# A change to a kernel

A Trainium2 kernel in raw Bass. Each change is traced through the code before it is run; then its result is given, and at the end why.

## The inputs

The reference program's inputs, by name, type and shape:

~~~text
x: float32 [50000, 128]
src: int32 [25000]
dst: int32 [25000]
edge_attr_32: float32 [25000, 32]
node_vec: float32 [50000]
L0_gnn_mW1: float32 [290, 128]
L0_gnn_mb1: float32 [128]
L0_gnn_mW2: float32 [128, 128]
L0_gnn_mb2: float32 [128]
L0_gnn_uW1: float32 [257, 128]
L0_gnn_ub1: float32 [128]
L0_gnn_uW2: float32 [128, 128]
L0_gnn_ub2: float32 [128]
L0_gnn_ln_gamma: float32 [128]
L0_gnn_ln_beta: float32 [128]
~~~

## The kernel

This version passes the check below. Parts that the changes do not touch are left out, as marked.

~~~python
from contextlib import ExitStack
import concourse.bass as bass
from concourse import mybir
P = 128
H = 128
EDGE_DIM = 32
NODES = 50000
EDGES = 25000
EPS = 1e-5
E_TILES = 4
E_STEP = E_TILES * P
EDGE_STEPS = -(-EDGES // E_STEP)
EDGES_PAD = EDGE_STEPS * E_STEP
EDGE_PAIRS = -(-EDGE_STEPS // 2)
EDGE_COLS = EDGES_PAD // P
N_TILES = 8
# ... lines 17 to 19 left out
NODE_BLOCKS = NODE_STEPS * N_TILES
# ... lines 21 to 23 left out
MSG_ROW = H + 1
WINDOW = 112
SEARCH = 256
# ... lines 27 to 30 left out
MSG_ROWS = EDGES_PAD + P
# ... lines 32 to 36 left out
RING = 4
NODE_LAG = 4
# ... lines 39 to 47 left out
WHOLE, EDGES_ONLY, NODES_ONLY = "whole", "edges", "nodes"
def wait(eng, semaphore, count):
    if isinstance(count, int) and count <= 0:
        return
    eng.wait_ge(semaphore, count)
def wait_apart(eng, semaphore, count, passed):
    if isinstance(count, int) and count <= 0:
        return
    eng.wait_ge(semaphore, count)
    eng.sem_inc(passed, 1)
class Step:
    def __init__(self, n, phase, quarter):
        self.n = n
        self.slot = phase % RING
        self.fills4 = quarter + phase // RING
        self.half = phase % 2
        self.fills2 = 2 * quarter + phase // 2
    def pair(self):
        return self.fills2
class Iteration:
    def __init__(self, mode, phase, quarter):
        self.mode = mode
# ... lines 70 to 78 left out
    def edge(self, shift):
        return self._step(shift, EDGE_STEPS, self.edges)
    def node(self, shift):
        return self._step(shift - self.lag, NODE_STEPS, self.nodes)
# ... lines 83 to 92 left out
    def begins_nodes(self):
        return isinstance(self.n, int) and self.n == (BEFORE_FLAG if self.mode == WHOLE else 0)
    def stats_before(self):
        return self.n + (EDGE_STEPS - 1 if self.mode == NODES_ONLY else 0)
PIPELINES = {WHOLE: (9, 45, NODE_STEPS + NODE_LAG + 2),
             EDGES_ONLY: (8, 44, EDGE_STEPS + 3),
             NODES_ONLY: (8, 48, NODE_STEPS + RING + 2)}
def run_pipeline(eng, mode, body, begin=0):
    first, last, total = PIPELINES[mode]
# ... lines 102 to 108 left out
def gnn_layer(nc, rows, x_steps, ends, dst_all, dst_seen, attr, node_vec, mW1, mb1, mW2, mb2, uW1, ub1, uW2, ub2,
# ... lines 110 to 116 left out
    coord_v = node_vec.rearrange("(s o j p) -> s o j p", o=1, j=N_TILES, p=P)
    msgs = nc.dram_tensor("msgs", (MSG_ROWS, MSG_ROW), f32, kind="Internal").ap()
    msgs_v = msgs[0:EDGES_PAD, :].rearrange("(s p t) f -> s p t f", p=P, t=E_TILES)
# ... lines 120 to 124 left out
    with ctx:
        def sb(name, shape, dt=f32):
            return ctx.enter_context(nc.sbuf_tensor(name, shape, dt))
        def pb(name, shape, dt=f32):
            return ctx.enter_context(nc.psum_tensor(name, shape, dt))
        def sem(name):
            return ctx.enter_context(nc.semaphore(name))
        const = sb("const_sb", [P, C_COLS])
        ident, lower = const[:, C_IDENT:C_IDENT + P], const[:, C_LOWER:C_LOWER + P]
        bound = const[0:LANES, C_BOUND:C_BOUND + PER_LANE + 1]
        search_from = const[0:LANES, C_SEARCH:C_SEARCH + PER_LANE + 1]
        dummy_row = const[:, C_DUMMY:C_DUMMY + 1]
        w_src, w_dst, w_feat = sb("w_src", [P, H]), sb("w_dst", [P, H]), sb("w_feat", [FEAT, H])
# ... lines 138 to 143 stand in the diff
        bias_rows, ones_bf = sb("bias_rows", [P, E_TILES, H], bf16), sb("ones_bf", [P, P], bf16)
        gamma_row, beta_row = sb("gamma_row", [P, 1, H]), sb("beta_row", [P, 1, H])
        b2_col, b2_cols, node_bias = sb("b2_col", [P, 1]), sb("b2_cols", [P, P]), sb("node_bias", [P, 1])
        seen, ones = sb("seen", [LANES, SEEN], i32), sb("ones", [LANES, 2 * SEARCH])
# ... lines 148 to 152 left out
        first_edge = sb("first_edge", [1, NODE_BLOCKS], i32)
        end_idx = [sb(f"end_idx{b}", [P, 2, E_TILES, 2], i32) for b in range(RING // 2)]
        ends_in = [sb(f"ends_in{b}", [P, 2, E_TILES, ROW]) for b in range(RING)]
        ends_norm = [sb(f"ends_norm{b}", [P, 2 * E_TILES, H]) for b in range(2)]
# ... lines 157 to 160 left out
        msg = [sb(f"msg{b}", [P, E_TILES, MSG_ROW]) for b in range(RING)]
# ... lines 162 to 165 left out
        msg_in = [sb(f"msg_in{b}", [P, N_TILES, MSG_ROW]) for b in range(2)]
        iota = sb("iota_sb", [P, N_TILES, P])
        match = [sb(f"match{b}", [P, N_TILES, P]) for b in range(2)]
# ... lines 169 to 189 left out
        sp_passed, pool_passed = sem("sp_passed"), sem("pool_passed")
        seen_loaded, consts_loaded, fold_loaded = sem("seen_loaded"), sem("consts_loaded"), sem("fold_loaded")
        weights_loaded, late_loaded, coord_rows_loaded = sem("weights_loaded"), sem("late_loaded"), sem("coord_rows_loaded")
        zeros_made, tail_cleared = sem("zeros_made"), sem("tail_cleared")
        search_ops, first_ready = sem("search_ops"), sem("first_ready")
        worst_ready, worst_turned = sem("worst_ready"), sem("worst_turned")
        first_stored, first_loaded, flag_known = sem("first_stored"), sem("first_loaded"), sem("flag_known")
        biases_spread, weights_multiplied, weights_copied = sem("biases_spread"), sem("weights_multiplied"), sem("weights_copied")
        node_bias_ready = sem("node_bias_ready")
        edge_loaded = [sem(f"edge_loaded{b}") for b in range(RING // 2)]
        attr_loaded = [sem(f"attr_loaded{b}") for b in range(RING // 2)]
        coords_moved = [sem(f"coords_moved{b}") for b in range(RING)]
        coords_turned, coords_copied = sem("coords_turned"), sem("coords_copied")
        bias_ops, bias_split = sem("bias_ops"), sem("bias_split")
        gathered = [sem(f"gathered{b}") for b in range(RING)]
# ... lines 205 to 211 stand in the diff
        hidden_e_summed, hidden_e_ready = sem("hidden_e_summed"), sem("hidden_e_ready")
        msg_summed, msg_ready = sem("msg_summed"), sem("msg_ready")
        x_beta_low_ready, x_beta_high_ready, x_norm_ready = sem("x_beta_low_ready"), sem("x_beta_high_ready"), sem("x_norm_ready")
        x_transposed, x_copied = sem("x_transposed"), sem("x_copied")
        match_ready, iota_loaded = sem("match_ready"), sem("iota_loaded")
        hidden_n_summed, hidden_n_ready = sem("hidden_n_summed"), sem("hidden_n_ready")
        update_summed, centred_ready, out_ready = sem("update_summed"), sem("centred_ready"), sem("out_ready")
        y_mean_ready, half_out = sem("y_mean_ready"), sem("half_out")
        ends_stats, x_stats, y_stats = sem("ends_stats"), sem("x_stats"), sem("y_stats")
        stat_ops, rstd_ready = sem("stat_ops"), sem("rstd_ready")
        table_cleared, lone_loaded, lone_equal_ready = sem("table_cleared"), sem("lone_loaded"), sem("lone_equal_ready")
        lone_repeats_ready, lone_row_ready = sem("lone_repeats_ready"), sem("lone_row_ready")
        lone_summed, lone_sums_ready, lone_scattered = sem("lone_summed"), sem("lone_sums_ready"), sem("lone_scattered")
        no_messages = sem("no_messages")
        agg_loaded = [sem(f"agg_loaded{b}") for b in range(2)]
        block = ctx.enter_context(nc.Block())
        def load_flag(eng):
# ... lines 229 to 237 stand in the diff
            with eng.Else():
                run_pipeline(eng, EDGES_ONLY, body, BEFORE_FLAG)
                if scatter:
                    scatter()
                run_pipeline(eng, NODES_ONLY, body)
        @block.sync
        def _(sp):
            def load_edges(s):
                b = s.slot
                for past in (b, b + 1):
                    wait_apart(sp, gathered[past], s.fills4 * 32 * E_TILES, sp_passed)
                wait_apart(sp, dst_copied, s.n - RING + 2, sp_passed)
                sp.dma_start(end_idx[b // 2][:, :, :, :].rearrange("p s t c -> p (s t c)"), ends_v[s.pair()]).then_inc(edge_loaded[b // 2], 16)
            def load_attr(s):
                b = s.slot
                wait_apart(sp, hidden_e_summed, s.n - RING + 2, sp_passed)
                sp.dma_start(feat_t[b // 2][0:EDGE_DIM, :, :].rearrange("f s e -> f (s e)"), attr_v[s.pair()]).then_inc(attr_loaded[b // 2], 16)
            def move_coords(s):
                b = s.slot
                wait_apart(sp, coords_copied, s.n + 1, sp_passed)
                wait_apart(sp, hidden_e_summed, s.n - RING + 1, sp_passed)
                for side in range(2):
                    sp.dma_start(feat_t[b // 2][EDGE_DIM + side:EDGE_DIM + side + 1, b % 2, :].rearrange("o (t p) -> o t p", p=P),
                                 coords[b][side * E_TILES:(side + 1) * E_TILES, :]).then_inc(coords_moved[b], 16)
            def load_nodes(k):
                b = k.slot
                wait_apart(sp, x_norm_ready, k.n - RING + 1, sp_passed)
                wait_apart(sp, x_beta_low_ready, k.n - RING + 1, sp_passed)
                wait_apart(sp, x_beta_high_ready, k.n - RING + 1, sp_passed)
                sp.dma_start(x_in[b][:, :, :], x_v[k.n]).then_inc(x_loaded[b], 16)
            def store_nodes(k):
                wait_apart(sp, out_ready, k.n + 1, sp_passed)
                if isinstance(k.n, int) and k.n == NODE_STEPS - 1:
                    tail = slice(N_TILES // 2, N_TILES)
                    sp.dma_start(out_v[k.n][:, tail, :], y_out[k.half][:, tail, :]).then_inc(stored[k.half], 16)
# ... lines 273 to 315 stand in the diff
                    store_nodes(done)
            def scatter():
                sp.wait_ge(first_loaded, 16)
                sp.wait_ge(tail_cleared, 16)
                for b in range(RING):
                    sp.wait_ge(msg_stored[b], 16 * len(range(b, EDGE_STEPS, RING)))
                with sp.Fori(0, TABLE_STEPS) as s:
                    sp.dma_start(table_clear[s], zeros[:, :, :]).then_inc(table_cleared, 16)
                with sp.Fori(0, EDGE_COLS) as i:
                    sp.wait_ge(lone_scattered, 16 * i)
                    sp.dma_start(lone_msg[:, :], msgs[bass.ds(P * i, P), :]).then_inc(lone_loaded, 16)
                    sp.dma_start(lone_own[:, :], dst_all.rearrange("(i p o) -> i p o", p=P, o=1)[i]).then_inc(lone_loaded, 16)
                    sp.dma_start(lone_dst[:, :], dst_all.rearrange("(i p) -> i p", p=P)[bass.ds(i, 1), :].broadcast_to([P, P])).then_inc(lone_loaded, 16)
            load_edges(Step(0, 0, 0))
# ... lines 330 to 332 left out
            sp.dma_start(msgs[EDGES_PAD:MSG_ROWS, :], zeros[:, 0:2, :].rearrange("p a b -> p (a b)")[:, 0:MSG_ROW]).then_inc(tail_cleared, 16)
# ... lines 334 to 336 left out
            sp.dma_start(first_edge[:, :], first_dram.rearrange("(o a) b -> o (a b)", o=1)).then_inc(first_loaded, 16)
            run_steps(sp, body, scatter)
# ... lines 339 to 341 left out
        def _(pool):
            nc.gpsimd.memset(zeros[:, :, :], 0.0).then_inc(zeros_made, 1)
            def gather(s, t, side, dst):
                nc.gpsimd.indirect_dma_start(
                    out=dst, out_offset=None, in_=rows,
                    in_offset=bass.IndirectOffsetOnAxis(ap=end_idx[s.slot // 2][:, s.slot % 2, t, side:side + 1], axis=0),
                ).then_inc(gathered[s.slot], 16)
            def body(it):
                new, later = it.edge(0), it.node(2)
                if new:
                    wait_apart(pool, edge_loaded[new.slot // 2], (new.fills4 + 1) * 16, pool_passed)
                    wait_apart(pool, ends_norm_ready, new.n - RING + 1, pool_passed)
                    wait_apart(pool, coords_turned, new.n - RING + 1, pool_passed)
                    for t in range(E_TILES):
                        gather(new, t, 0, ends_in[new.slot][:, 0, t, :])
                        gather(new, t, 1, ends_in[new.slot][:, 1, t, :])
                if later and it.node(0):
                    pool.wait_ge(x_loaded[later.slot], 16 * (later.fills4 + 1))
# ... lines 360 to 366 stand in the diff
                pool.wait_ge(table_cleared, 16 * TABLE_STEPS)
                with pool.Fori(0, EDGE_COLS) as i:
                    wait_apart(pool, lone_row_ready, i + 1, pool_passed)
                    wait_apart(pool, lone_sums_ready, i + 1, pool_passed)
                    nc.gpsimd.indirect_dma_start(
                        out=table, out_offset=bass.IndirectOffsetOnAxis(ap=lone_row[:, 0:1], axis=0),
                        in_=lone_sums[:, :], in_offset=None, compute_op=ALU.add,
                    ).then_inc(lone_scattered, 16)
            for dst, source in (
                    (gamma_row[:, 0, :], gamma.rearrange("(o n) -> o n", o=1).broadcast_to([P, H])),
                    (beta_row[:, 0, :], beta.rearrange("(o n) -> o n", o=1).broadcast_to([P, H]))):
                pool.dma_start(dst, source).then_inc(late_loaded, 16)
            pool.dma_start(iota[:, :, :].rearrange("p j m -> p (j m)"), iota_row.rearrange("(o n) -> o n", o=1).broadcast_to([P, N_STEP])).then_inc(iota_loaded, 16)
            run_steps(pool, body, scatter)
        @block.tensor
        def _(pe):
            def cols(t):
                return slice(t * P, (t + 1) * P)
# ... lines 385 to 387 left out
            pe.wait_ge(fold_loaded, 16 * N_FOLD)
# ... lines 389 to 397 left out
            pe.wait_ge(bias_split, 1)
            def body(it):
                near, k, own, e = it.node(1), it.node(0), it.edge(-1), it.edge(-2)
                def begin_messages():
                    if not e:
                        return
                    pe.wait_ge(ends_copied, e.n + 1)
                    wait(pe, msg_ready, e.n)
                    nc.tensor.matmul(ps_e[:, :], w_src[:, :], ends_t[:, 0:E_STEP], start=True, stop=False)
                    nc.tensor.matmul(ps_e[:, :], w_dst[:, :], ends_t[:, E_STEP:], start=False, stop=False)
                    pe.wait_ge(attr_loaded[e.slot // 2], (e.fills4 + 1) * 16)
                    pe.wait_ge(coords_moved[e.slot], (e.fills4 + 1) * 32)
                    nc.tensor.matmul(ps_e[:, :], w_feat[:, :], feat_t[e.slot // 2][:, e.slot % 2, :], start=False, stop=True).then_inc(hidden_e_summed, 1)
                def turn_coords():
                    if not own:
                        return
                    pe.wait_ge(gathered[own.slot], (own.fills4 + 1) * 32 * E_TILES)
                    wait(pe, coords_copied, own.n)
                    nc.tensor.transpose(ps_f[0:COORDS, 0:P], ends_in[own.slot][:, :, :, H].rearrange("p s t -> p (s t)"), ident).then_inc(coords_turned, 1)
                def turn_nodes(edges_copied):
# ... lines 418 to 420 left out
                    wait(pe, x_copied, near.n)
                    wait(pe, ends_copied, edges_copied)
                    for j in range(N_TILES):
                        last = nc.tensor.transpose(ps_t[:, cols(j)], x_norm[near.half][:, j, :], ident)
                    last.then_inc(x_transposed, 1)
                def end_messages():
# ... lines 427 to 429 left out
                    nc.tensor.matmul(ps_e[:, :], ones_bf[:, :], bias_rows[:, :, :].rearrange("p t h -> p (t h)"), start=True, stop=False)
                    for t in range(E_TILES):
                        last = nc.tensor.matmul(ps_e[:, cols(t)], hidden_e[:, cols(t)], w_fold[:, :], start=False, stop=t == E_TILES - 1)
                    last.then_inc(msg_summed, 1)
                def turn_ends(nodes_copied):
                    if not own:
                        return
                    pe.wait_ge(ends_norm_ready, own.n + 1)
                    wait(pe, ends_copied, own.n)
                    wait(pe, x_copied, nodes_copied)
# ... lines 440 to 452 stand in the diff
                pe.wait_ge(coord_loaded[k.half], 16 * (k.fills2 + 1))
                if isinstance(k.n, int) and k.n == 0:
                    pe.wait_ge(coord_rows_loaded, 32)
                if it.mode == NODES_ONLY:
                    pe.wait_ge(agg_loaded[k.half], 16 * (k.fills2 + 1))
                for half in range(2):
                    tiles = range(half * E_TILES, (half + 1) * E_TILES)
                    bank = slice(half * E_STEP, (half + 1) * E_STEP)
                    wait(pe, hidden_n_ready, 2 * k.n - 1 + half)
                    nc.tensor.matmul(ps_hid[:, bank], w_node[:, :], h_t[k.half][:, bank], start=True, stop=False)
                    pe.wait_ge(match_ready, 2 * k.n + 1 + half)
                    for j in tiles:
                        last = nc.tensor.matmul(ps_hid[:, cols(j)], msg_in[k.half][0:WINDOW + 1, j, 0:H], match[k.half][0:WINDOW + 1, j, :],
                                                start=False, stop=j == tiles[-1] and it.mode == WHOLE)
                        if it.mode == NODES_ONLY:
                            last = nc.tensor.matmul(ps_hid[:, cols(j)], agg_in[k.half][:, j, :], ident, is_transpose=True,
                                                    start=False, stop=j == tiles[-1])
                    last.then_inc(hidden_n_summed, 1)
                turn_ends(it.nodes_upto(1))
                for half in range(2):
                    wait(pe, centred_ready, 2 * k.n - 1 + half)
                    pe.wait_ge(hidden_n_ready, 2 * k.n + 1 + half)
                    tiles = range(half * E_TILES, (half + 1) * E_TILES)
                    for j in tiles:
                        nc.tensor.matmul(ps_upd[:, cols(j)], hidden_n[:, cols(j)], w_out[:, :], start=j == tiles[0], stop=False)
                    for j in tiles:
                        last = nc.tensor.matmul(ps_upd[:, cols(j)], h_t[k.half][:, cols(j)], ident, is_transpose=True,
                                                start=False, stop=j == tiles[-1])
                    last.then_inc(update_summed, 1)
            def scatter():
# ... lines 483 to 486 left out
            run_steps(pe, body, scatter)
        @block.scalar
        def _(act):
            for dst, source in (
                    (w_msg[:, :], mW2), (w_agg[:, :], uW1[H:2 * H, :]), (w_node[:, :], uW1[0:H, :]),
                    (mb2_col[:, :], mb2.rearrange("(p o) -> p o", o=1)),
                    (b2_col[:, :], ub2.rearrange("(p o) -> p o", o=1)),
                    (ub1_col[:, :], ub1.rearrange("(p o) -> p o", o=1))):
                act.dma_start(dst, source).then_inc(fold_loaded, 16)
            for dst, source in (
                    (w_src[:, :], mW1[0:H, :]), (w_dst[:, :], mW1[H:2 * H, :]),
                    (w_feat[:, :], mW1[2 * H:2 * H + FEAT, :]),
                    (mb1_col[:, :], mb1.rearrange("(p o) -> p o", o=1)), (w_out[:, :], uW2)):
                act.dma_start(dst, source).then_inc(weights_loaded, 16)
# ... lines 501 to 506 stand in the diff
            nc.scalar.activation(w_fold[:, :], ps_hid[:, 0:P], ACT.Copy)
            nc.scalar.activation(fold_bias[:, 0, :], ps_hid[:, E_STEP:E_STEP + P], ACT.Copy).then_inc(weights_copied, 1)
            act.wait_ge(node_bias_ready, 1)
            act.wait_ge(weights_loaded, 16 * N_WEIGHTS)
            def body(it):
                later, near, k, own, e = it.node(2), it.node(1), it.node(0), it.edge(-1), it.edge(-2)
                was = (it.phase - 1) % RING
                def norm(dst, source, c, function=ACT.Identity):
                    return nc.scalar.activation(dst, source, function, bias=minus[was][:, c:c + 1], scale=rstd[was][:, c:c + 1])
                def activate_edges():
                    if not e:
                        return
                    act.wait_ge(hidden_e_summed, e.n + 1)
                    wait(act, msg_summed, e.n)
                    nc.scalar.activation(hidden_e[:, :], ps_e[:, :], ACT.Silu, bias=mb1_col[:, :]).then_inc(hidden_e_ready, 1)
                def copy_coords():
                    if not own:
                        return
                    act.wait_ge(coords_turned, own.n + 1)
                    wait(act, hidden_e_summed, own.n - RING + 1)
                    nc.scalar.activation(coords[own.slot][:, :], ps_f[0:COORDS, 0:P], ACT.Copy).then_inc(coords_copied, 1)
                def copy_nodes():
# ... lines 529 to 531 left out
                    wait(act, update_summed, 2 * near.n - 2)
                    nc.scalar.activation(h_t[near.half][:, :], ps_t[:, :], ACT.Identity, bias=b2_col[:, :]).then_inc(x_copied, 1)
                def evict_messages():
# ... lines 535 to 537 left out
                    wait(act, msg_stored[e.slot], 16 * e.fills4)
                    nc.scalar.activation(msg[e.slot][:, :, 0:H], ps_e[:, :].rearrange("p (t h) -> p t h", t=E_TILES), ACT.Copy).then_inc(msg_ready, 1)
                def norm_ends():
                    if not own:
                        return
                    act.wait_ge(edge_loaded[own.slot // 2], (own.fills4 + 1) * 16)
                    wait(act, msg_stored[own.slot], 16 * own.fills4)
                    nc.scalar.activation(msg[own.slot][:, :, H:H + 1], end_idx[own.slot // 2][:, own.slot % 2, :, 1:2], ACT.Copy).then_inc(dst_copied, 1)
                    act.wait_ge(rstd_ready, 2 * it.stats_before())
                    act.wait_ge(gathered[own.slot], (own.fills4 + 1) * 32 * E_TILES)
                    wait(act, ends_transposed, own.n - 1)
                    for t in range(E_TILES):
                        norm(ends_norm[own.half][:, t, :], ends_in[own.slot][:, 0, t, 0:H], t)
                        last = norm(ends_norm[own.half][:, E_TILES + t, :], ends_in[own.slot][:, 1, t, 0:H], E_TILES + t)
                    last.then_inc(ends_norm_ready, 1)
                def copy_ends():
                    if not own:
                        return
                    act.wait_ge(ends_transposed, own.n + 1)
                    wait(act, hidden_e_summed, own.n)
                    nc.scalar.activation(ends_t[:, :], ps_t[:, :], ACT.Relu).then_inc(ends_copied, 1)
                def norm_nodes():
                    if not later:
                        return
                    act.wait_ge(rstd_ready, 2 * it.stats_before())
                    act.wait_ge(x_loaded[later.slot], 16 * (later.fills4 + 1))
                    wait(act, x_transposed, later.n - 1)
                    for j in range(N_TILES):
# ... lines 566 to 574 stand in the diff
                    norm_nodes()
                    return
                activate_edges()
                copy_coords()
                copy_nodes()
                evict_messages()
                norm_ends()
                for half in range(2):
                    bank = slice(half * E_STEP, (half + 1) * E_STEP)
                    act.wait_ge(hidden_n_summed, 2 * k.n + 1 + half)
                    wait(act, update_summed, 2 * k.n - 1 + half)
                    nc.scalar.activation(hidden_n[:, bank], ps_hid[:, bank], ACT.Silu, bias=node_bias[:, :]).then_inc(hidden_n_ready, 1)
                copy_ends()
                norm_nodes()
            run_steps(act, body)
        STAT_OPS = 10
        BIAS_AT = 32
        HALF = N_TILES // 2
        X_AT = 2 * E_TILES
        Y_AT = X_AT + N_TILES
        @block.vector
        def _(dve):
            V = nc.vector
# ... lines 598 to 602 left out
            for g in range(PER_LANE + 1):
                at = g * (LANE_EDGES // PER_LANE)
                last = V.scalar_tensor_tensor(is_below[:, g, :], seen[:, at:at + 2 * SEARCH], bound[:, g:g + 1], ones[:, :],
                                              ALU.is_lt, ALU.mult, accum_out=below[:, g:g + 1])
            V.tensor_tensor(step_down[:, :], seen[:, SEARCH:SEARCH + LANE_EDGES], seen[:, SEARCH + 1:SEARCH + LANE_EDGES + 1],
                            ALU.subtract).then_inc(search_ops, 1)
# ... lines 609 to 615 left out
            V.tensor_tensor(held[:, :], first_f[:, 1:PER_LANE + 1], first_f[:, 0:PER_LANE], ALU.subtract)
# ... lines 617 to 622 left out
            V.tensor_scalar(wrong[:, 3:4], limits[:, 2:3], -float(WINDOW), None, ALU.add).then_inc(search_ops, 1)
            dve.wait_ge(search_ops, 7)
            V.tensor_reduce(worst[0:LANES, :], wrong[:, :], AX.X, ALU.max).then_inc(worst_ready, 1)
            dve.wait_ge(fold_loaded, 16 * N_FOLD)
            V.tensor_copy(mb2_cols[:, :], mb2_col[:, :].broadcast_to([P, P]))
            V.tensor_copy(b2_cols[:, :], b2_col[:, :].broadcast_to([P, P])).then_inc(biases_spread, 1)
            dve.wait_ge(worst_turned, 1)
            V.tensor_reduce(worst_all[:, :], ps_t[0:1, E_STEP:E_STEP + P], AX.X, ALU.max).then_inc(search_ops, 1)
            dve.wait_ge(search_ops, 8)
            V.tensor_scalar(sorted_near[:, :], worst_all[:, :], 0.0, None, ALU.is_le).then_inc(flag_known, 1)
# ... lines 633 to 654 stand in the diff
                b, was = it.phase % RING, (it.phase - 1) % RING
                def centre(j):
                    if not prev:
                        return
                    if j == 0:
                        dve.wait_ge(y_mean_ready, 2 * prev.n + 2)
                        wait(dve, out_ready, prev.n)
                        if isinstance(prev.n, int) and prev.n == 0:
                            dve.wait_ge(late_loaded, 16 * N_LATE)
                    last = V.scalar_tensor_tensor(centred[:, j, :], ps_upd[:, j * P:(j + 1) * P], y_mean[:, j:j + 1], gamma_row[:, 0, :],
                                                  ALU.subtract, ALU.mult)
                    if j % HALF == HALF - 1:
                        last.then_inc(centred_ready, 1)
# ... lines 668 to 676 stand in the diff
                    tiles = slice(half * HALF, (half + 1) * HALF)
                    V.scalar_tensor_tensor(match[k.half][0:WINDOW, tiles, :], iota[0:WINDOW, tiles, :],
                                           const[0:WINDOW, bass.ds(C_BASE + N_TILES * k.n, 1)],
                                           msg_in[k.half][0:WINDOW, tiles, H:H + 1].broadcast_to([WINDOW, HALF, P]),
                                           ALU.add, ALU.is_equal).then_inc(match_ready, 1)
                def finish(j):
                    if not done:
                        return
                    if j == 0:
                        dve.wait_ge(centred_ready, 2 * done.n + 2)
                        dve.wait_ge(rstd_ready, 2 * it.stats_before())
                        dve.wait_ge(x_beta_low_ready, done.n + 1)
                        dve.wait_ge(x_beta_high_ready, done.n + 1)
                        wait(dve, stored[done.half], 16 * done.fills2)
                    last = V.scalar_tensor_tensor(y_out[done.half][:, j, :], centred[:, j, :], rstd[was][:, Y_AT + j:Y_AT + j + 1],
                                                  x_beta[done.slot][:, j, :], ALU.mult, ALU.add)
                    if j == HALF - 1 and isinstance(done.n, int) and done.n == NODE_STEPS - 1:
                        last.then_inc(half_out, 1)
                    if j == N_TILES - 1:
                        last.then_inc(out_ready, 1)
                def add_beta():
                    if not later:
                        return
                    wait(dve, out_ready, later.n - RING + 1)
                    if isinstance(later.n, int) and later.n == 0:
                        dve.wait_ge(late_loaded, 16 * N_LATE)
                    if not k:
                        V.tensor_tensor(x_beta[later.slot][:, 0:POOL_TILES, :], x_in[later.slot][:, 0:POOL_TILES, :],
                                        beta_row[:, :, :].broadcast_to([P, POOL_TILES, H]), ALU.add).then_inc(x_beta_low_ready, 1)
                    V.tensor_tensor(x_beta[later.slot][:, POOL_TILES:, :], x_in[later.slot][:, POOL_TILES:, :],
                                    beta_row[:, :, :].broadcast_to([P, N_TILES - POOL_TILES, H]), ALU.add).then_inc(x_beta_high_ready, 1)
                def x_stat(n, j):
                    if not n:
                        return
                    if j == 0:
                        dve.wait_ge(x_loaded[n.slot], 16 * (n.fills4 + 1))
                    last = V.bn_stats(stats[:, X_AT + j, :], x_in[n.slot][:, j, :])
                    if j == N_TILES - 1:
                        last.then_inc(x_stats, 1)
                def y_stat(j):
                    if not prev:
                        return
                    if j % HALF == 0:
                        dve.wait_ge(update_summed, 2 * prev.n + 1 + j // HALF)
                    last = V.bn_stats(stats[:, Y_AT + j, :], ps_upd[:, j * P:(j + 1) * P])
                    if j == N_TILES - 1:
                        last.then_inc(y_stats, 1)
# ... lines 724 to 734 left out
                def between(j):
                    if late:
                        centre(j)
                    else:
                        x_stat(ahead, j)
# ... lines 740 to 747 left out
                else:
                    for j in range(N_TILES):
                        y_stat(j)
                        finish(j)
                    sum_means()
                    match_nodes(0)
                    halve_means()
# ... lines 755 to 769 stand in the diff
                    add_beta()
                    return
                base = it.stats_before() * STAT_OPS
                lo = 0 if new else X_AT if nxt else Y_AT
                hi = Y_AT + N_TILES if prev else Y_AT if nxt else X_AT
                at = slice(lo, hi)
                if new:
                    dve.wait_ge(ends_stats, new.n + 1)
                if nxt:
                    dve.wait_ge(x_stats, nxt.n + 1)
                wait(dve, rstd_ready, 2 * it.stats_before())
                V.tensor_tensor(s_sub[:, at], stats[:, at, 1], stats[:, at, 4], ALU.subtract).then_inc(stat_ops, 1)
# ... lines 782 to 811 left out
                wait(dve, ends_norm_ready, it.edges_upto(-RING))
                wait(dve, x_norm_ready, it.nodes_upto(-1))
                V.scalar_tensor_tensor(rstd[b][:, at], root_q[:, at], ROOT_B[1], root_r[:, at], ALU.add, ALU.mult).then_inc(rstd_ready, 1)
                dve.wait_ge(rstd_ready, 2 * it.stats_before() + 1)
                V.scalar_tensor_tensor(minus[b][:, at], s_add[:, at], -0.5, rstd[b][:, at], ALU.mult, ALU.mult).then_inc(rstd_ready, 1)
            def scatter():
                V.memset(msg_in[0][0:WINDOW, :, :], 0.0)
                V.memset(msg_in[1][0:WINDOW, :, :], 0.0).then_inc(no_messages, 1)
                with dve.Fori(0, EDGE_COLS) as i:
# ... lines 821 to 823 left out
                    dve.wait_ge(lone_equal_ready, i + 1)
                    V.tensor_scalar(lone_repeats[:, :], lone_upto[:, :], -1.0, float(DUMMY + P), ALU.add, ALU.mult).then_inc(lone_repeats_ready, 1)
                    dve.wait_ge(lone_repeats_ready, i + 1)
                    V.scalar_tensor_tensor(lone_row[:, :], lone_repeats[:, :], dummy_row, lone_own[:, :], ALU.min, ALU.max).then_inc(lone_row_ready, 1)
# ... lines 828 to 834 stand in the diff
    import concourse.bacc as bacc
    from concourse.bass_utils import run_bass_kernel_spmd
    x, node_vec, src, dst, attr = (np.asarray(a) for a in (x, node_vec, src, dst, edge_attr_32))
    vec = np.zeros(NODES_PAD, node_vec.dtype)
# ... lines 839 to 848 left out
    ends = ends.reshape(EDGE_PAIRS, 2, P, 2 * E_TILES).transpose(0, 2, 1, 3).reshape(EDGE_PAIRS * P, 4 * E_TILES)
# ... lines 850 to 857 left out
    attr_pad = attr_pad.reshape(EDGE_PAIRS, 2, P, E_TILES, EDGE_DIM).transpose(0, 4, 1, 3, 2).reshape(EDGE_PAIRS * EDGE_DIM, 2 * E_STEP)
# ... lines 859 to 879 left out
~~~

## The check

Each version is built for the chip and then run in the instruction-level simulator with its race detector on. The run must end, and the outputs must be finite and agree with the reference within bounds. A version can fail by a data race, a semaphore race, a deadlock, NaN or inf, wrong values, a read of memory that it has not written, or a refusal by the build. The simulator fills memory that was never written with NaN and refuses most reads of bytes that still belong to an earlier tile.

## Change 1, to the kernel above

~~~diff
--- before.py
+++ after.py
@@ -138,6 +138,7 @@
         w_node, w_agg, w_msg, w_msg_t = sb("w_node", [P, H]), sb("w_agg", [P, H]), sb("w_msg", [P, H]), sb("w_msg_t", [P, H])
         w_fold, w_out = sb("w_fold", [P, H]), sb("w_out", [P, H])
         mb1_col, ub1_col, mb2_col = (sb(n, [P, 1]) for n in ("mb1_col", "ub1_col", "mb2_col"))
+        spare = sb("spare", [P, 1])
         mb2_cols, fold_bias = sb("mb2_cols", [P, P]), sb("fold_bias", [P, 1, H])
         bias_rest = [sb(f"bias_rest{b}", [P, 1, H]) for b in range(2)]
         bias_part = [sb(f"bias_part{b}", [P, 1, H], bf16) for b in range(3)]
@@ -205,7 +206,7 @@
         msg_stored = [sem(f"msg_stored{b}") for b in range(RING)]
         x_loaded = [sem(f"x_loaded{b}") for b in range(RING)]
         coord_loaded = [sem(f"coord_loaded{b}") for b in range(2)]
-        msg_loaded = [sem(f"msg_loaded{b}") for b in range(2)]
+        msg_loaded = [[sem(f"msg_loaded{b}{h}") for h in range(2)] for b in range(2)]
         stored = [sem(f"stored{b}") for b in range(2)]
         dst_copied, ends_norm_ready = sem("dst_copied"), sem("ends_norm_ready")
         ends_transposed, ends_copied = sem("ends_transposed"), sem("ends_copied")
@@ -229,9 +230,11 @@
             eng.wait_ge(flag_known, 1)
             return eng.value_load(sorted_near[0:1, 0:1], min_val=0, max_val=1)
         N_FOLD, N_WEIGHTS, N_LATE = 6, 5, 2
-        def run_steps(eng, body, scatter=None):
+        def run_steps(eng, body, scatter=None, after_first=None):
             for n in range(BEFORE_FLAG):
                 body(Iteration(EDGES_ONLY, n, 0))
+            if after_first:
+                after_first()
             flag = load_flag(eng)
             with eng.If(flag > 0):
                 run_pipeline(eng, WHOLE, body, BEFORE_FLAG)
@@ -273,43 +276,68 @@
                 else:
                     sp.dma_start(out_v[k.n], y_out[k.half][:, :, :]).then_inc(stored[k.half], 16)
             def body(it):
-                soon, done, e = it.node(1), it.node(-2), it.edge(-2)
-                if soon and it.mode == WHOLE:
+                soon, k, done, e, own = it.node(1), it.node(0), it.node(-2), it.edge(-2), it.edge(-1)
+                def load_ahead():
+                    if further := it.node(5):
+                        if it.begins_nodes():
+                            for n in range(further.n):
+                                load_nodes(Step(n, n, 0))
+                        load_nodes(further)
+                def load_pairs():
+                    if (s := it.edge(2)) and s.slot % 2 == 0:
+                        load_edges(s)
+                    if (s := it.edge(0)) and s.slot % 2 == 0:
+                        load_attr(s)
+                def store_messages():
+                    if not e:
+                        return
+                    wait_apart(sp, dst_copied, e.n + 1, sp_passed)
+                    wait_apart(sp, msg_ready, e.n + 1, sp_passed)
+                    sp.dma_start(msgs_v[e.n], msg[e.slot][:, :, :]).then_inc(msg_stored[e.slot], 16)
+                def load_row():
+                    if not soon:
+                        return
+                    wait_apart(sp, hidden_n_summed, 2 * soon.n - 2, sp_passed)
+                    sp.dma_start(match[soon.half][WINDOW:WINDOW + 1, :, :], coord_v[soon.n]).then_inc(coord_loaded[soon.half], 16)
+                def find_windows():
+                    if not soon or it.mode != WHOLE:
+                        return None
                     if isinstance(soon.n, int) and soon.n == 0:
                         sp.wait_ge(first_loaded, 16)
                         sp.wait_ge(tail_cleared, 16)
                         sp.wait_ge(msg_stored[0], 16)
-                    firsts = [sp.value_load(first_edge[0:1, bass.ds(N_TILES * soon.n + j, 1)]) for j in range(N_TILES)]
-                if k := it.node(5):
-                    if it.begins_nodes():
-                        for n in range(k.n):
-                            load_nodes(Step(n, n, 0))
-                    load_nodes(k)
-                if e:
-                    wait_apart(sp, dst_copied, e.n + 1, sp_passed)
-                    wait_apart(sp, msg_ready, e.n + 1, sp_passed)
-                    sp.dma_start(msgs_v[e.n], msg[e.slot][:, :, :]).then_inc(msg_stored[e.slot], 16)
-                if s := it.edge(-1):
-                    move_coords(s)
-                if (s := it.edge(2)) and s.slot % 2 == 0:
-                    load_edges(s)
-                if (s := it.edge(0)) and s.slot % 2 == 0:
-                    load_attr(s)
-                if soon:
-                    wait_apart(sp, hidden_n_summed, 2 * soon.n - 2, sp_passed)
-                    sp.dma_start(match[soon.half][WINDOW:WINDOW + 1, :, :], coord_v[soon.n]).then_inc(coord_loaded[soon.half], 16)
-                if done and e:
-                    store_nodes(done)
-                if soon and it.mode == WHOLE:
-                    if past := it.edge(2 - NODE_LAG):
-                        wait_apart(sp, msg_stored[past.slot], 16 * (past.fills4 + 1), sp_passed)
-                    for j in range(N_TILES):
-                        sp.dma_start(msg_in[soon.half][0:WINDOW, j, :], msgs[bass.ds(firsts[j], WINDOW), :]).then_inc(msg_loaded[soon.half], 16)
-                elif soon:
+                    return [sp.value_load(first_edge[0:1, bass.ds(N_TILES * soon.n + j, 1)]) for j in range(N_TILES)]
+                def load_windows(firsts):
+                    if not soon:
+                        return
+                    if it.mode == WHOLE:
+                        if past := it.edge(2 - NODE_LAG):
+                            wait_apart(sp, msg_stored[past.slot], 16 * (past.fills4 + 1), sp_passed)
+                        for j in range(N_TILES):
+                            sp.dma_start(msg_in[soon.half][0:WINDOW, j, :], msgs[bass.ds(firsts[j], WINDOW), :]).then_inc(
+                                msg_loaded[soon.half][2 * j // N_TILES], 16)
+                        return
                     if isinstance(soon.n, int) and soon.n == 0:
                         sp.wait_ge(lone_scattered, 16 * EDGE_COLS)
                     sp.dma_start(agg_in[soon.half][:, :, :], table_v[soon.n]).then_inc(agg_loaded[soon.half], 16)
-                if done and not e:
+                if not k:
+                    load_ahead()
+                    if own:
+                        move_coords(own)
+                    load_pairs()
+                    firsts = find_windows()
+                    store_messages()
+                    load_row()
+                    load_windows(firsts)
+                else:
+                    if own:
+                        move_coords(own)
+                    store_messages()
+                    load_row()
+                    load_windows(find_windows())
+                    load_ahead()
+                    load_pairs()
+                if done:
                     if isinstance(done.n, int) and done.n == NODE_STEPS - 1:
                         sp.wait_ge(half_out, 1)
                         sp.dma_start(out_v[done.n][:, 0:N_TILES // 2, :], y_out[done.half][:, 0:N_TILES // 2, :]).then_inc(stored[done.half], 16)
@@ -360,7 +388,10 @@
                     if isinstance(later.n, int) and later.n == 2:
                         pool.wait_ge(late_loaded, 16 * N_LATE)
                     wait(pool, out_ready, later.n - RING + 1)
-                    wait(pool, match_ready, 2 * later.n - 2)
+                    if isinstance(later.n, int) and later.n == 2:
+                        pool.wait_ge(x_beta_low_ready, 2)
+                    else:
+                        wait(pool, match_ready, 2 * later.n - 2)
                     nc.gpsimd.tensor_tensor(x_beta[later.slot][:, 0:POOL_TILES, :], x_in[later.slot][:, 0:POOL_TILES, :],
                                             beta_row[:, :, :].broadcast_to([P, POOL_TILES, H]), ALU.add).then_inc(x_beta_low_ready, 1)
             def scatter():
@@ -440,13 +471,15 @@
                     for t in range(2 * E_TILES):
                         last = nc.tensor.transpose(ps_t[:, cols(t)], ends_norm[own.half][:, t, :], ident)
                     last.then_inc(ends_transposed, 1)
-                begin_messages()
-                turn_coords()
                 if not k:
+                    turn_coords()
+                    begin_messages()
                     turn_ends(it.nodes_upto(0))
                     end_messages()
                     turn_nodes(it.edges_upto(-1))
                     return
+                begin_messages()
+                turn_coords()
                 turn_nodes(it.edges_upto(-2))
                 end_messages()
                 pe.wait_ge(x_copied, k.n + 1)
@@ -501,6 +534,8 @@
             for b in range(2):
                 act.dma_start(msg_in[b][WINDOW:WINDOW + 1, :, 0:H],
                               uW1[2 * H:2 * H + 1, :].rearrange("(o j) n -> o j n", j=1).broadcast_to([1, N_TILES, H])).then_inc(coord_rows_loaded, 16)
+            act.wait_ge(fold_loaded, 16 * N_FOLD)
+            nc.scalar.activation(spare[:, :], mb2_col[:, :], ACT.Silu)
             act.wait_ge(weights_multiplied, 1)
             nc.scalar.activation(w_msg_t[:, :], ps_t[:, 0:P], ACT.Copy).then_inc(weights_copied, 1)
             act.wait_ge(weights_multiplied, 2)
@@ -566,9 +601,9 @@
                         last = norm(x_norm[later.half][:, j, :], x_in[later.slot][:, j, :], 2 * E_TILES + j, ACT.Relu)
                     last.then_inc(x_norm_ready, 1)
                 if not k:
+                    copy_coords()
+                    activate_edges()
                     norm_ends()
-                    activate_edges()
-                    copy_coords()
                     copy_ends()
                     evict_messages()
                     copy_nodes()
@@ -633,22 +668,23 @@
             dve.wait_ge(weights_multiplied, 2)
             V.tensor_tensor(node_bias[:, :], ub1_col[:, :], ps_upd[:, 0:1], ALU.subtract).then_inc(node_bias_ready, 1)
             dve.wait_ge(weights_copied, 2)
-            V.memset(ones_bf[:, :], 1.0)
-            V.memset(bias_rows[:, :, :], 0.0)
-            V.tensor_copy(bias_part[0][:, :, :], fold_bias[:, :, :]).then_inc(bias_ops, 1)
-            dve.wait_ge(bias_ops, 1)
-            V.tensor_tensor(bias_rest[0][:, :, :], fold_bias[:, :, :], bias_part[0][:, :, :], ALU.subtract).then_inc(bias_ops, 1)
-            dve.wait_ge(bias_ops, 2)
-            V.tensor_copy(bias_part[1][:, :, :], bias_rest[0][:, :, :]).then_inc(bias_ops, 1)
-            dve.wait_ge(bias_ops, 3)
-            V.tensor_tensor(bias_rest[1][:, :, :], bias_rest[0][:, :, :], bias_part[1][:, :, :], ALU.subtract).then_inc(bias_ops, 1)
-            dve.wait_ge(bias_ops, 4)
-            V.tensor_copy(bias_part[2][:, :, :], bias_rest[1][:, :, :]).then_inc(bias_ops, 1)
-            dve.wait_ge(bias_ops, 5)
-            for part in range(3):
-                row = slice(BIAS_AT * part, BIAS_AT * part + 1)
-                last = V.tensor_copy(bias_rows[row, :, :], bias_part[part][row, :, :].broadcast_to([1, E_TILES, H]))
-            last.then_inc(bias_split, 1)
+            def split_bias():
+                V.memset(ones_bf[:, :], 1.0)
+                V.memset(bias_rows[:, :, :], 0.0)
+                V.tensor_copy(bias_part[0][:, :, :], fold_bias[:, :, :]).then_inc(bias_ops, 1)
+                dve.wait_ge(bias_ops, 1)
+                V.tensor_tensor(bias_rest[0][:, :, :], fold_bias[:, :, :], bias_part[0][:, :, :], ALU.subtract).then_inc(bias_ops, 1)
+                dve.wait_ge(bias_ops, 2)
+                V.tensor_copy(bias_part[1][:, :, :], bias_rest[0][:, :, :]).then_inc(bias_ops, 1)
+                dve.wait_ge(bias_ops, 3)
+                V.tensor_tensor(bias_rest[1][:, :, :], bias_rest[0][:, :, :], bias_part[1][:, :, :], ALU.subtract).then_inc(bias_ops, 1)
+                dve.wait_ge(bias_ops, 4)
+                V.tensor_copy(bias_part[2][:, :, :], bias_rest[1][:, :, :]).then_inc(bias_ops, 1)
+                dve.wait_ge(bias_ops, 5)
+                for part in range(3):
+                    row = slice(BIAS_AT * part, BIAS_AT * part + 1)
+                    last = V.tensor_copy(bias_rows[row, :, :], bias_part[part][row, :, :].broadcast_to([1, E_TILES, H]))
+                last.then_inc(bias_split, 1)
             def body(it):
                 new = it.edge(0)
                 ahead, nxt, later, k, prev, done = it.node(4), it.node(3), it.node(2), it.node(0), it.node(-1), it.node(-2)
@@ -668,9 +704,9 @@
                 def match_nodes(half):
                     if not k:
                         return
+                    if it.mode == WHOLE:
+                        dve.wait_ge(msg_loaded[k.half][half], 16 * HALF * (k.fills2 + 1))
                     if half == 0:
-                        if it.mode == WHOLE:
-                            dve.wait_ge(msg_loaded[k.half], 16 * N_TILES * (k.fills2 + 1))
                         wait(dve, hidden_n_summed, 2 * k.n - 2)
                         if isinstance(k.n, int) and k.n == 0:
                             dve.wait_ge(iota_loaded, 16)
@@ -755,15 +791,15 @@
                     match_nodes(1)
                     for j in range(N_TILES):
                         centre(j)
+                if nxt and it.begins_nodes():
+                    for j in range(N_TILES):
+                        x_stat(nxt, j)
                 if new:
                     dve.wait_ge(gathered[new.slot], (new.fills4 + 1) * 32 * E_TILES)
                     for t in range(E_TILES):
                         V.bn_stats(stats[:, t, :], ends_in[new.slot][:, 0, t, 0:H])
                         last = V.bn_stats(stats[:, E_TILES + t, :], ends_in[new.slot][:, 1, t, 0:H])
                     last.then_inc(ends_stats, 1)
-                if nxt and it.begins_nodes():
-                    for j in range(N_TILES):
-                        x_stat(nxt, j)
                 if not (new or nxt or prev):
                     for j in range(N_TILES):
                         x_stat(ahead, j)
@@ -828,7 +864,7 @@
                     dve.wait_ge(lone_summed, i + 1)
                     V.tensor_copy(lone_sums[:, :], ps_f[:, 0:P]).then_inc(lone_sums_ready, 1)
                 dve.wait_ge(no_messages, 1)
-            run_steps(dve, body, scatter)
+            run_steps(dve, body, scatter, split_bias)
 def kernel(x, src, dst, edge_attr_32, node_vec, L0_gnn_mW1, L0_gnn_mb1, L0_gnn_mW2, L0_gnn_mb2, L0_gnn_uW1,
            L0_gnn_ub1, L0_gnn_uW2, L0_gnn_ub2, L0_gnn_ln_gamma, L0_gnn_ln_beta):
     import numpy as np
~~~

### Trace

1. The hunks, in diff order.
- `spare` [P,1] f32 in SBUF.
- `msg_loaded` goes from 2 to 4 semaphores, `[b][h]`.
- `run_steps` gains `after_first`, called between the pre-flag bodies and `load_flag`.
- The SP body is regrouped into helpers with two orders (`not k` or `k`), touching x_in, end_idx, feat_t, msgs, match row 112, msg_in, agg_in and y_out.
- Pool: at `later.n == 2` the wait changes from `match_ready` 2 to `x_beta_low_ready` 2.
- PE: `turn_coords` goes before `begin_messages` when `not k` (ps_f, ps_e).
- ACT: a new wait on `fold_loaded` and a Silu of mb2_col into spare.
- ACT: the `not k` order becomes copy_coords, activate_edges, norm_ends.
- DVE: the bias split is wrapped in `split_bias`, passed as `after_first`.
- DVE: `match_nodes` waits per half.
- DVE: the first `x_stat(nxt)` now precedes the edge `bn_stats`.

2. BEFORE_FLAG stands in left-out lines. The printed code suggests 1: at `begins_nodes` the catch-up statistic is for `nxt = node(3)`, which is node 0 when n + 3 - 4 = 0. The next steps use n = 1 for the first WHOLE iteration.

3. Does moving the bias split starve PE into a cycle? PE waits `pe.wait_ge(bias_split, 1)` before any body. DVE body 0 now comes first; it waits for `gathered[0]` 128 and its own statistics. Pool's gather 0 needs `edge_loaded[0]` 16; its `ends_norm_ready` and `coords_turned` counts are negative and skipped. SP issues `load_edges(Step(0, 0, 0))` before its bodies. DVE's `ends_norm_ready` count is not positive at n=0. Nothing there needs PE, and a PE-dependent gather would first occur at n=4 (`coords_turned` ≥ 1). No cycle arises.

4. Are the split's operands still ready and its results still ordered? `dve.wait_ge(weights_copied, 2)` stays ahead, outside the function, so fold_bias is complete. Inside, each dependent op keeps its `bias_ops` wait, 1 to 5. PE's only printed reads of ones_bf and bias_rows are behind `bias_split`. The call `run_steps(dve, body, scatter, split_bias)` matches the parameter order.

5. The Silu: its input is one of the six DMAs counted by `fold_loaded`, and the wait is 16 * 6 = 96. ACT issued those DMAs before the wait, so it cannot hold them up. A non-Copy function without a bias already appears as `ACT.Relu` in `copy_ends`, so the form builds. spare is [P,1] to [P,1], is never read, and costs 4 bytes of data per partition. Silu is already used on this engine.

6. msg_loaded counts. `2 * j // N_TILES` gives 0 for j=0..3 and 1 for j=4..7, four DMAs each, so 64 per fill; the wait is `16 * HALF * (fills2 + 1)` = 64 for nodes 0 and 1, 128 for nodes 2 and 3. Could half 1 of msg_in be read too early? DVE half 1 waits `[half][1]` before reading tiles 4..7. PE uses tiles 0..3 after `match_ready` 2k+1 and 4..7 after 2k+2. Refill of the same half buffer sits behind `load_row`'s `hidden_n_summed` ≥ 2*soon.n-2, both PE halves of soon-2, which follow both DVE waits. Increments of successive fills thus cannot mix. NODES_ONLY skips the waits by the mode test.

7. SP, first trips.
- n=0: own and e are absent, `load_pairs` loads edge pair 2,3 with counts 0, and attr 0.
- n=1: further = node 1+5-4 = 2, so nodes 0 and 1 and then 2 load without positive waits.
- n=2: store of edge 0.
- n=3: soon = 0, k absent. `load_ahead` for node 4 waits `x_norm_ready`, `x_beta_low_ready` and `x_beta_high_ready` ≥ 1, all from iteration 2 work. `find_windows` waits `msg_stored[0]` 16, issued at n=2. Then edge 1 is stored and `load_windows` waits `msg_stored[1]`, past = edge(-2) = 1. The store precedes its wait.

8. SP, `not k` order: `load_edges` for edge i+2 waits `dst_copied` ≥ i before edge i-2 is stored. Does ACT need that store for the copy? `norm_ends` of own=i-1 waits `msg_stored` of edge i-5, stored in iteration i-3. It now also follows `activate_edges` for e=i-2, which needs PE's sum, attr and `coords_moved` of i-2, issued by SP in i-1. No cycle.

9. SP, `k` order, middle trip i=20: own=19, e=18, k=16, soon=17. `move_coords` waits `coords_copied` 20, which ACT reaches after `activate_edges`; PE does begin_messages then turn_coords. Store waits `msg_ready` 19. Row waits `hidden_n_summed` 32, node 15 done. Windows wait for store 18. Only then node 21 loads, waiting for norms and betas 18, produced by iteration 19. Edges 22,23 wait `dst_copied` 20 from ACT iteration 20, whose ring needs only the store of edge 15. DVE node 16 uses windows issued in iteration 19. Does anything in iteration 20 need the delayed loads? Node 21 is first used by `x_stat(ahead)` in iteration 21 and end_idx by gather 22. No.

10. Last trips: k is absent for the final two iterations, so the first order runs with absent loads. `store_nodes` is at the end in all cases. The first-half store is under an int test of NODE_STEPS-1, and `half_out` and `store_nodes`' tail slice use the same test. `stored` for the earlier step of that half is still waited by `finish`.

11. NODES_ONLY: `load_row` precedes the agg load, keeping the `hidden_n_summed` guard on `agg_in[soon.half]`. soon=0 still waits `lone_scattered`.

12. Pool and DVE both increment `x_beta_low_ready`. Can their increments mix? DVE adds 1 and 2 for nodes 0 and 1 (`if not k`). Pool's first is node 2, after waiting for 2. The dropped `match_ready` 2 also stood after those adds. x_beta[2] is a first write; x_in[2] and beta_row have their waits. Node 3 returns to `match_ready` 4. Reuse of slot 0 at node 4 waits `out_ready` 1.

13. PE and ACT swap. `turn_coords` waits `gathered` and `coords_copied` ≥ own.n, so ps_f has been read. `begin_messages` retains `msg_ready` ≥ e.n and `ends_copied`. ACT's `copy_coords` waits `coords_turned`; overwriting coords waits `hidden_e_summed` ≥ own.n-3, which follows the move DMA through `coords_moved`. `activate_edges` waits `hidden_e_summed` and `msg_summed`. None leans on a wait inside `norm_ends`, and PE's order of ps_e writes is unchanged.

14. First `x_stat(nxt)` before edge stats: at n=1 it waits `x_loaded[0]` 16, and SP's `load_ahead` is first in that iteration. It writes columns from X_AT = 8; edge stats write 0..7. Both `ends_stats` and `x_stats` are still awaited before `s_sub`. The left-out lines 740 to 747 are not touched by the swap.

15. Weighing: no fault found. The riskiest new access is DVE's read of msg_in tiles 4..7, closed by `dve.wait_ge(msg_loaded[k.half][half], 16 * HALF * (k.fills2 + 1))`; the riskiest wait is PE behind the delayed `bias_split`, closed by body 0 needing only SP and Pool. The forecast is a pass, with residual doubt in unprinted lines.

Verdict before the run: it passes the check (chance of passing: 89 in 100).

### Result

The version passed the check. It also gave the right result on a Trainium2 chip.

## Why change 1 passed

A near version failed with a semaphore race:

~~~text
SemaphoreRace: SP (I-103) waits for semaphore $161 x_beta_low_ready >= 1, which can be met by DVE (I-8189) (incremented it to 1) and also by DVE (I-8189) (incremented it to 1), DVE (I-8235) (incremented it to 3): on hardware the wait may pass after either.
~~~

From that version to this one:

~~~diff
--- before.py
+++ after.py
@@ -389,5 +389,7 @@
                         pool.wait_ge(late_loaded, 16 * N_LATE)
                     wait(pool, out_ready, later.n - RING + 1)
-                    if not (isinstance(later.n, int) and later.n == 2):
+                    if isinstance(later.n, int) and later.n == 2:
+                        pool.wait_ge(x_beta_low_ready, 2)
+                    else:
                         wait(pool, match_ready, 2 * later.n - 2)
                     nc.gpsimd.tensor_tensor(x_beta[later.slot][:, 0:POOL_TILES, :], x_in[later.slot][:, 0:POOL_TILES, :],
~~~

`x_beta_low_ready` has two writers. DVE increments it for nodes 0 and 1 under `if not k:`; Pool takes over at `later.n == 2`, when `it.node(0)` exists. Where the wait does not count Pool's first increment, a count such as `wait_apart(sp, x_beta_low_ready, k.n - RING + 1, sp_passed)` names a particular node only if that increment follows the DVE increments that the wait counts, or the wait itself. Following both of DVE's is enough.

Here `pool.wait_ge(x_beta_low_ready, 2)` makes it so. Before that increment only DVE's two can raise the count. From node 3 Pool waits for `match_ready` 4 (2 * 3 - 2), and DVE adds no more low halves.

The near version let Pool skip any such wait at node 2; `out_ready` has a count of -1 there and is skipped too. In its message DVE (I-8189) increments to 1 and DVE (I-8235) to 3, so another increment fell between them. The printed code has only Pool as the other writer, so it is likely Pool's for node 2, though the message does not name Pool. SP (I-103), waiting for 1, is likely `load_nodes` for node 4. The rule that applies where, as here, each increment adds 1: an increment that a wait did not count is a semaphore race when it is ordered after neither the wait nor the increments that the wait counted, and the wait can be met by those and also with it in place of one of them. The old `match_ready` 2 also ordered Pool, since DVE matches node 0 after both adds; the new wait replaces it with the direct one.

The trace in hindsight. The forecast was right. Step 12 decided it: it named the two incrementing engines, the wait for 2 and the return to `match_ready` 4. Of these the near version lacked only the wait for 2. Step 15 ranked the `msg_in` half read and the delayed `bias_split` above this handover, although the near version failed at the handover. Step 2 guessed the left-out `BEFORE_FLAG` as 1, and the first trips in steps 7 and 14 rest on it; the printed `begins_nodes` uses fit that value but do not state it. Step 14 also set aside left-out lines. The pass settles the doubts about a cycle through `bias_split` and about the regrouped SP order for the simulated run; the chip result shows a right output there.

To carry over. When a semaphore's increments pass from one engine to another and the wait before the handover is changed or removed, check, for each wait on the semaphore, that the second engine's first increment, where the wait does not count it, is still ordered after the increments that the wait counts or after the wait itself.
